# Spread of the early row loads, filler matmuls around the attention block, and later waits for the group-mean constant

A Trainium2 kernel in raw Bass, reviewed for correctness before it was run.

## The reference

~~~python
import numpy as np
import jax
import jax.numpy as jnp
def _softmax(x, axis=-1):
    return jax.nn.softmax(x, axis=axis)
def _gelu(x):
    return jax.nn.gelu(x, approximate=True)
def _silu(x):
    return jax.nn.silu(x)
def _sigmoid(x):
    return jax.nn.sigmoid(x)
def _layernorm(x, axis=-1, eps=1e-05):
    m = jnp.mean(x, axis=axis, keepdims=True)
    v = jnp.var(x, axis=axis, keepdims=True)
    return (x - m) / jnp.sqrt(v + eps)
def _scatter_add(tgt, idx, src, axis=0):
    return tgt.at[idx].add(src)
def _segment_sum(src, seg, n):
    return jax.ops.segment_sum(src, seg, n)
kernel_name = 'mk_conv_preact_d2_conv_nchw256_r2_a3f990'
def setup_inputs(seed: int=0):
    np.random.seed(seed)
    _w = jnp.asarray
    def _rec_inputs():
        import jax
        import jax.numpy as jnp
        _gk = jax.random.key(seed)
        x = -9.26e-05 + 0.9999 * jax.random.normal(jax.random.fold_in(_gk, 1), (4, 128, 96, 96), jnp.float32)
        return x
    x = _rec_inputs()
    def _L0_conv_setup():
        import jax, jax.numpy as jnp
        from jax import lax
        import numpy as np
        DEC_LO = np.array([0.035226291882100656, -0.08544127388224149, -0.13501102001039084, 0.4598775021193313, 0.8068915093133388, 0.3326705529509569], dtype=np.float32)
        DEC_HI = np.array([-0.3326705529509569, 0.8068915093133388, -0.4598775021193313, -0.13501102001039084, 0.08544127388224149, 0.035226291882100656], dtype=np.float32)
        REC_LO = DEC_LO[::-1].copy()
        REC_HI = np.array([0.035226291882100656, 0.08544127388224149, -0.13501102001039084, -0.4598775021193313, 0.8068915093133388, -0.3326705529509569], dtype=np.float32)
        L = 6
        DN = ('NCHW', 'OIHW', 'NCHW')
        H0_A = jnp.asarray(DEC_LO[::-1].copy())
        H1_A = jnp.asarray(DEC_HI[::-1].copy())
        G0_S = jnp.asarray(REC_LO[::-1].copy())
        G1_S = jnp.asarray(REC_HI[::-1].copy())
        def _sep_conv(x, f, axis, stride=1, lhs_dil=1, pad=0):
            C = x.shape[1]
            if axis == 2:
                k = jnp.tile(f.reshape(1, 1, -1, 1), (C, 1, 1, 1))
                strides, dil, padding = ((stride, 1), (lhs_dil, 1), ((pad, pad), (0, 0)))
            else:
                k = jnp.tile(f.reshape(1, 1, 1, -1), (C, 1, 1, 1))
                strides, dil, padding = ((1, stride), (1, lhs_dil), ((0, 0), (pad, pad)))
            return lax.conv_general_dilated(x, k, strides, padding, lhs_dilation=dil, dimension_numbers=DN, feature_group_count=C)
        def _dwt2(x):
            lo = _sep_conv(x, H0_A, 3, stride=2, pad=L - 2)
            hi = _sep_conv(x, H1_A, 3, stride=2, pad=L - 2)
            ll = _sep_conv(lo, H0_A, 2, stride=2, pad=L - 2)
            lh = _sep_conv(lo, H1_A, 2, stride=2, pad=L - 2)
            hl = _sep_conv(hi, H0_A, 2, stride=2, pad=L - 2)
            hh = _sep_conv(hi, H1_A, 2, stride=2, pad=L - 2)
            return (ll, lh, hl, hh)
        def _idwt2(ll, lh, hl, hh):
            lo = _sep_conv(ll, G0_S, 2, lhs_dil=2, pad=1) + _sep_conv(lh, G1_S, 2, lhs_dil=2, pad=1)
            hi = _sep_conv(hl, G0_S, 2, lhs_dil=2, pad=1) + _sep_conv(hh, G1_S, 2, lhs_dil=2, pad=1)
            return _sep_conv(lo, G0_S, 3, lhs_dil=2, pad=1) + _sep_conv(hi, G1_S, 3, lhs_dil=2, pad=1)
        def _dw3x3(x, w):
            return lax.conv_general_dilated(x, w, (1, 1), ((1, 1), (1, 1)), dimension_numbers=DN, feature_group_count=x.shape[1])
        def _ssl(x, conv5_w, conv7_w, conv9_w):
            ll, lh, hl, hh = _dwt2(x)
            return _idwt2(_dw3x3(ll, conv5_w), _dw3x3(lh, conv5_w), _dw3x3(hl, conv7_w), _dw3x3(hh, conv9_w))
        key = jax.random.key(seed)
        ks = jax.random.split(key, 7)
        B, C, H, W, HEADS = (4, 128, 96, 96, 8)
        s = 0.05
        return {'x': jax.random.normal(ks[0], (B, C, H, W), jnp.float32), 'qkv_w': jax.random.normal(ks[1], (2 * C, C), jnp.float32) * s, 'qkv_conv_w': jax.random.normal(ks[2], (2 * C, 1, 3, 3), jnp.float32) * s, 'conv5_w': jax.random.normal(ks[3], (C, 1, 3, 3), jnp.float32) * s, 'conv7_w': jax.random.normal(ks[4], (C, 1, 3, 3), jnp.float32) * s, 'conv9_w': jax.random.normal(ks[5], (C, 1, 3, 3), jnp.float32) * s, 'proj_w': jax.random.normal(ks[6], (C, C), jnp.float32) * s, 'temperature': jnp.ones((1, HEADS, 1, 1), jnp.float32), 'num_heads': HEADS}
    _L0_conv_all = _L0_conv_setup()
    _L0_conv_in = {k: v for k, v in _L0_conv_all.items() if k in ('qkv_w', 'qkv_conv_w', 'conv5_w', 'conv7_w', 'conv9_w', 'proj_w', 'temperature')}
    del _L0_conv_all
    def _L1_conv_setup():
        import jax, jax.numpy as jnp
        import numpy as np
        from jax import lax
        EPS = 1e-05
        @jax.custom_vjp
        def ste_sign(x):
            return jnp.sign(x)
        def _ste_sign_fwd(x):
            return (jnp.sign(x), x)
        def _ste_sign_bwd(res, g):
            x = res
            return (g * (jnp.abs(x) <= 1.0).astype(g.dtype),)
        ste_sign.defvjp(_ste_sign_fwd, _ste_sign_bwd)
        @jax.custom_vjp
        def bin_weight(w):
            alpha = jnp.mean(jnp.abs(w), axis=(1, 2, 3), keepdims=True)
            return jnp.sign(w) * alpha
        def _bw_fwd(w):
            return (bin_weight(w), w)
        def _bw_bwd(res, g):
            w = res
            return (g * (jnp.abs(w) <= 1.0).astype(g.dtype),)
        bin_weight.defvjp(_bw_fwd, _bw_bwd)
        def conv3x3(x, w):
            return lax.conv_general_dilated(x, w, window_strides=(1, 1), padding=((1, 1), (1, 1)), dimension_numbers=('NCHW', 'OIHW', 'NCHW'))
        def batchnorm(x, gamma, beta):
            mean = jnp.mean(x, axis=(0, 2, 3), keepdims=True)
            var = jnp.var(x, axis=(0, 2, 3), keepdims=True)
            xn = (x - mean) * lax.rsqrt(var + EPS)
            return xn * gamma[None, :, None, None] + beta[None, :, None, None]
        key = jax.random.key(seed)
        k1, k2, k3 = jax.random.split(key, 3)
        N, C, H, W = (32, 128, 56, 56)
        return {'x': jax.random.normal(k1, (N, C, H, W), dtype=jnp.float32), 'w1': jax.random.normal(k2, (C, C, 3, 3), dtype=jnp.float32) * 0.05, 'gamma1': jnp.ones((C,), dtype=jnp.float32), 'beta1': jnp.zeros((C,), dtype=jnp.float32), 'w2': jax.random.normal(k3, (C, C, 3, 3), dtype=jnp.float32) * 0.05, 'gamma2': jnp.ones((C,), dtype=jnp.float32), 'beta2': jnp.zeros((C,), dtype=jnp.float32)}
    _L1_conv_all = _L1_conv_setup()
    _L1_conv_in = {k: v for k, v in _L1_conv_all.items() if k in ('w1', 'gamma1', 'beta1', 'w2', 'gamma2', 'beta2')}
    del _L1_conv_all
    return {'x': x, 'L0_conv_qkv_w': _L0_conv_in['qkv_w'], 'L0_conv_qkv_conv_w': _L0_conv_in['qkv_conv_w'], 'L0_conv_conv5_w': _L0_conv_in['conv5_w'], 'L0_conv_conv7_w': _L0_conv_in['conv7_w'], 'L0_conv_conv9_w': _L0_conv_in['conv9_w'], 'L0_conv_proj_w': _L0_conv_in['proj_w'], 'L0_conv_temperature': _L0_conv_in['temperature'], 'L1_conv_w1': _L1_conv_in['w1'], 'L1_conv_gamma1': _L1_conv_in['gamma1'], 'L1_conv_beta1': _L1_conv_in['beta1'], 'L1_conv_w2': _L1_conv_in['w2'], 'L1_conv_gamma2': _L1_conv_in['gamma2'], 'L1_conv_beta2': _L1_conv_in['beta2']}
def reference(x, L0_conv_qkv_w, L0_conv_qkv_conv_w, L0_conv_conv5_w, L0_conv_conv7_w, L0_conv_conv9_w, L0_conv_proj_w, L0_conv_temperature, L1_conv_w1, L1_conv_gamma1, L1_conv_beta1, L1_conv_w2, L1_conv_gamma2, L1_conv_beta2):
    import jax
    import jax.numpy as jnp
    def _L0_conv_ref(x, qkv_w, qkv_conv_w, conv5_w, conv7_w, conv9_w, proj_w, temperature, num_heads):
        import jax, jax.numpy as jnp
        from jax import lax
        import numpy as np
        DEC_LO = np.array([0.035226291882100656, -0.08544127388224149, -0.13501102001039084, 0.4598775021193313, 0.8068915093133388, 0.3326705529509569], dtype=np.float32)
        DEC_HI = np.array([-0.3326705529509569, 0.8068915093133388, -0.4598775021193313, -0.13501102001039084, 0.08544127388224149, 0.035226291882100656], dtype=np.float32)
        REC_LO = DEC_LO[::-1].copy()
        REC_HI = np.array([0.035226291882100656, 0.08544127388224149, -0.13501102001039084, -0.4598775021193313, 0.8068915093133388, -0.3326705529509569], dtype=np.float32)
        L = 6
        DN = ('NCHW', 'OIHW', 'NCHW')
        H0_A = jnp.asarray(DEC_LO[::-1].copy())
        H1_A = jnp.asarray(DEC_HI[::-1].copy())
        G0_S = jnp.asarray(REC_LO[::-1].copy())
        G1_S = jnp.asarray(REC_HI[::-1].copy())
        def _sep_conv(x, f, axis, stride=1, lhs_dil=1, pad=0):
            C = x.shape[1]
            if axis == 2:
                k = jnp.tile(f.reshape(1, 1, -1, 1), (C, 1, 1, 1))
                strides, dil, padding = ((stride, 1), (lhs_dil, 1), ((pad, pad), (0, 0)))
            else:
                k = jnp.tile(f.reshape(1, 1, 1, -1), (C, 1, 1, 1))
                strides, dil, padding = ((1, stride), (1, lhs_dil), ((0, 0), (pad, pad)))
            return lax.conv_general_dilated(x, k, strides, padding, lhs_dilation=dil, dimension_numbers=DN, feature_group_count=C)
        def _dwt2(x):
            lo = _sep_conv(x, H0_A, 3, stride=2, pad=L - 2)
            hi = _sep_conv(x, H1_A, 3, stride=2, pad=L - 2)
            ll = _sep_conv(lo, H0_A, 2, stride=2, pad=L - 2)
            lh = _sep_conv(lo, H1_A, 2, stride=2, pad=L - 2)
            hl = _sep_conv(hi, H0_A, 2, stride=2, pad=L - 2)
            hh = _sep_conv(hi, H1_A, 2, stride=2, pad=L - 2)
            return (ll, lh, hl, hh)
        def _idwt2(ll, lh, hl, hh):
            lo = _sep_conv(ll, G0_S, 2, lhs_dil=2, pad=1) + _sep_conv(lh, G1_S, 2, lhs_dil=2, pad=1)
            hi = _sep_conv(hl, G0_S, 2, lhs_dil=2, pad=1) + _sep_conv(hh, G1_S, 2, lhs_dil=2, pad=1)
            return _sep_conv(lo, G0_S, 3, lhs_dil=2, pad=1) + _sep_conv(hi, G1_S, 3, lhs_dil=2, pad=1)
        def _dw3x3(x, w):
            return lax.conv_general_dilated(x, w, (1, 1), ((1, 1), (1, 1)), dimension_numbers=DN, feature_group_count=x.shape[1])
        def _ssl(x, conv5_w, conv7_w, conv9_w):
            ll, lh, hl, hh = _dwt2(x)
            return _idwt2(_dw3x3(ll, conv5_w), _dw3x3(lh, conv5_w), _dw3x3(hl, conv7_w), _dw3x3(hh, conv9_w))
        b, c, h, w = x.shape
        eps = 1e-12
        kv = jnp.einsum('oc,bchw->bohw', qkv_w, x)
        kv = _dw3x3(kv, qkv_conv_w)
        k, v = jnp.split(kv, 2, axis=1)
        q = _ssl(x, conv5_w, conv7_w, conv9_w)
        d = c // num_heads
        q = q.reshape(b, num_heads, d, h * w)
        k = k.reshape(b, num_heads, d, h * w)
        v = v.reshape(b, num_heads, d, h * w)
        q = q / jnp.maximum(jnp.linalg.norm(q, axis=-1, keepdims=True), eps)
        k = k / jnp.maximum(jnp.linalg.norm(k, axis=-1, keepdims=True), eps)
        attn = jax.nn.softmax(jnp.einsum('bhdn,bhen->bhde', q, k) * temperature, axis=-1)
        out = jnp.einsum('bhde,bhen->bhdn', attn, v).reshape(b, c, h, w)
        return jnp.einsum('oc,bchw->bohw', proj_w, out)
    def _L1_conv_ref(x, w1, gamma1, beta1, w2, gamma2, beta2):
        import jax, jax.numpy as jnp
        import numpy as np
        from jax import lax
        EPS = 1e-05
        @jax.custom_vjp
        def ste_sign(x):
            return jnp.sign(x)
        def _ste_sign_fwd(x):
            return (jnp.sign(x), x)
        def _ste_sign_bwd(res, g):
            x = res
            return (g * (jnp.abs(x) <= 1.0).astype(g.dtype),)
        ste_sign.defvjp(_ste_sign_fwd, _ste_sign_bwd)
        @jax.custom_vjp
        def bin_weight(w):
            alpha = jnp.mean(jnp.abs(w), axis=(1, 2, 3), keepdims=True)
            return jnp.sign(w) * alpha
        def _bw_fwd(w):
            return (bin_weight(w), w)
        def _bw_bwd(res, g):
            w = res
            return (g * (jnp.abs(w) <= 1.0).astype(g.dtype),)
        bin_weight.defvjp(_bw_fwd, _bw_bwd)
        def conv3x3(x, w):
            return lax.conv_general_dilated(x, w, window_strides=(1, 1), padding=((1, 1), (1, 1)), dimension_numbers=('NCHW', 'OIHW', 'NCHW'))
        def batchnorm(x, gamma, beta):
            mean = jnp.mean(x, axis=(0, 2, 3), keepdims=True)
            var = jnp.var(x, axis=(0, 2, 3), keepdims=True)
            xn = (x - mean) * lax.rsqrt(var + EPS)
            return xn * gamma[None, :, None, None] + beta[None, :, None, None]
        identity = x
        out = ste_sign(x)
        out = conv3x3(out, bin_weight(w1))
        out = batchnorm(out, gamma1, beta1)
        out = ste_sign(out)
        out = conv3x3(out, bin_weight(w2))
        out = batchnorm(out, gamma2, beta2)
        return out + identity
    def _gn(v, G=32, eps=1e-05):
        B_, C_, H_, W_ = v.shape
        g = v.reshape(B_, G, C_ // G, H_, W_)
        m = jnp.mean(g, axis=(2, 3, 4), keepdims=True)
        s = jnp.var(g, axis=(2, 3, 4), keepdims=True)
        return ((g - m) / jnp.sqrt(s + eps)).reshape(v.shape)
    def _ln_c(v, eps=1e-06):
        m = jnp.mean(v, axis=1, keepdims=True)
        s = jnp.var(v, axis=1, keepdims=True)
        return (v - m) / jnp.sqrt(s + eps)
    def _ln_t(v, eps=1e-05):
        m = jnp.mean(v, axis=-1, keepdims=True)
        s = jnp.var(v, axis=-1, keepdims=True)
        return (v - m) / jnp.sqrt(s + eps)
    def _to_tokens(v):
        B_, C_, H_, W_ = v.shape
        return v.reshape(B_, C_, H_ * W_).transpose(0, 2, 1)
    def _from_tokens(t, like):
        B_, C_, H_, W_ = like.shape
        return t.transpose(0, 2, 1).reshape(B_, C_, H_, W_)
    x = x + _L0_conv_ref(_gn(x), L0_conv_qkv_w, L0_conv_qkv_conv_w, L0_conv_conv5_w, L0_conv_conv7_w, L0_conv_conv9_w, L0_conv_proj_w, L0_conv_temperature, 8)
    x = x + _L1_conv_ref(_gn(x), L1_conv_w1, L1_conv_gamma1, L1_conv_beta1, L1_conv_w2, L1_conv_gamma2, L1_conv_beta2)
    return x
_drawn_inputs = setup_inputs
def setup_inputs(seed=0):
    import zlib
    import numpy as np
    out = dict(_drawn_inputs(seed))
    spreads = {'L0_conv_temperature': (1.0, 0.2),
     'L1_conv_gamma1': (1.0, 0.2),
     'L1_conv_beta1': (0.0, 0.1),
     'L1_conv_gamma2': (1.0, 0.2),
     'L1_conv_beta2': (0.0, 0.1)}
    factors = {}
    for name, (base, spread) in spreads.items():
        noise = np.random.default_rng([zlib.crc32(name.encode()), seed]).standard_normal(out[name].shape)
        drawn = base * np.exp(spread * noise) if base else spread * noise
        out[name] = jnp.asarray(drawn.astype(out[name].dtype))
    for name, factor in factors.items():
        out[name] = (out[name] * factor).astype(out[name].dtype)
    return out
~~~

## The kernel before

This version passed the check below.

Parts that the change does not touch are left out, as marked.

~~~python
from contextlib import ExitStack
import numpy as np
import concourse.bass as bass
from concourse import mybir
F32 = mybir.dt.float32
F16 = mybir.dt.float16
BF16 = mybir.dt.bfloat16
ALU = mybir.AluOpType
ACT = mybir.ActivationFunctionType
AX = mybir.AxisListType
ds = bass.ds
NIMG, C, H, W = 4, 128, 96, 96
HW = H * W
HEADS = 8
HD = C // HEADS
GC = 4
NG = C // GC
GPH = HD // GC
SB = 50
S2B = 2 * SB
WP = W + 2
ROWS = 4
CH = ROWS * W
NCH = H // ROWS
KT, KPB = 14, 3
NKB = -(-S2B // KT)
KROWS = 3 * 3 * KT
KCOLS = NKB * KT
MT, MPB, RUN = 7, 3, 4
NMB = -(-W // MT)
MROWS = 3 * 6 * MT
MCOLS = NMB * MT
EDGES = (((0, 0), (SB // RUN, SB % RUN)), (((SB - 2) // RUN, (SB - 2) % RUN), ((S2B - 2) // RUN, (S2B - 2) % RUN)))
PADN = WP * WP
SLAB = NIMG * H // NG
GUARD = 1e-30
STORES = 3
STORED = NIMG * 6 // STORES * 16
KEY_ROOM = 8.0
def constants():
# ... lines 41 to 91 left out
    pick = np.tile(np.concatenate([np.eye(2 * HD), 2 * np.eye(2 * HD)], 1), (RUN, 1)).astype(np.float32)
    return {
        "ana": parts(ana), "key_place": key_place, "key_part": key_part, "map_place": map_place, "map_part": map_part,
        "key_diag": np.tile(np.eye(KT, dtype=np.float16), (9, 1)),
        "map_diag": np.tile(np.eye(MT, dtype=np.float16), (18, 1)), "null_cols": null_cols.reshape(-1),
        "group_mean": group_mean, "first_of_group": first_of_group, "pick": pick,
        "copies": np.tile(np.eye(HD, dtype=np.float32), (1, HEADS)),
# ... lines 99 to 101 left out
def small_weight_scale(nc, wait, dst, raw):
    wait(nc.vector.tensor_reduce(dst, raw, AX.X, ALU.max, apply_absolute_value=True))
    wait(nc.vector.tensor_scalar(dst, dst, GUARD, None, ALU.max))
EARLY = {"xraw": (H, 2 * GC * NIMG * W, F32), "kt": (H, 2 * GC * NIMG * 2 * WP, F16), "ana": (H, 2 * S2B, F16),
# ... lines 106 to 118 left out
ATTENTION = {"gram": (2 * HD * RUN, HEADS * NIMG * 4 * HD), "gcor": (HD, HEADS * NIMG * HD), None: (0, 512),
             "pick": (2 * HD * RUN, 4 * HD), "eye": (HD, HD), "proj_t": (C, C), "qtaps": (HD, HEADS * 27),
             "kmax": (HD, HEADS * HD), "temp": (HD, HEADS), "copies": (HD, C), "own_head": (C, HEADS)}
def attention_tiles(p):
    tiles, at = {}, 0
    for name, (rows, n) in ATTENTION.items():
        tiles[name] = p["x_first"][0:rows, at:at + n] if rows else None
        at += n
    return tiles
def load_x_rows(sp, d, early, im, i, slot, signal):
    raw = early["xraw"].rearrange("h (s n) -> h s n", s=2)
    sp.dma_start(raw[:, slot, im * GC * W:(im + 1) * GC * W].rearrange("h (c w) -> h c w", c=GC),
                 d["x_rows"][:, im, ds(i * GC, GC), :]).then_inc(signal, 16)
def load_key_rows(sp, d, early, im, i, slot, signal):
    kt = early["kt"].rearrange("h (s c n) -> h s c n", s=2, c=GC * NIMG)
    sp.dma_start(kt[:, slot, im * GC:(im + 1) * GC, :], d["keys_rows"][:, im, ds(i * GC, GC), :]).then_inc(signal, 16)
def block_stats_and_projections(nc, d, p):
    with ExitStack() as ctx:
        def sb(name, shape, dt=F32):
            return ctx.enter_context(nc.sbuf_tensor(name, shape, dt))
        def sem(name):
            return ctx.enter_context(nc.semaphore(name))
        QCH = 4
        NPC = NCH // QCH
        NBUF = STORES
        NBK = 6
        THIRD = HW // 3
        STATS = 18
        x = sb("b1_x", [C, NIMG - 1, HW])
        khl = sb("b1_khl", [C, NBUF, QCH * ROWS, 2, WP], F16)
        vout = sb("b1_vout", [C, NBUF, QCH * ROWS, WP])
        zero = sb("b1_zero", [C, WP])
# ... lines 151 to 168 left out
        psum_k = [ctx.enter_context(nc.psum_tensor(f"b1_pk{i}", [C, 512], F32)) for i in range(NBK)]
        psum_s = ctx.enter_context(nc.psum_tensor("b1_ps", [C, 512], F32))
        psum_t = ctx.enter_context(nc.psum_tensor("b1_pt", [C, 512], F32))
# ... lines 172 to 197 left out
        MEAN_SUM, VAR_SUM, ROOT, BIAS = 22, 30, 36, 47
        SPREAD = 12
# ... lines 200 to 207 left out
        def _(sp):
# ... lines 209 to 220 left out
            for n in range(NIMG * NPC):
                b, piece = n // NPC, n % NPC
                sp.wait_ge(s_lo, QCH * (n + 1))
                sp.dma_start(d["keys_c"][:, b, piece * QCH * ROWS * 2 * WP:(piece + 1) * QCH * ROWS * 2 * WP],
                             khl[:, n % NBUF, :, :, :].rearrange("p r s c -> p (r s c)")).then_inc(s_st[0][n % NBUF], 16)
                if n == NPC:
                    sp.wait_ge(s_ready, 1)
                    sp.dma_start(d["key_unscale"], key_unscale[:]).then_inc(s_us, 16)
                    sp.wait_ge(s_hi, 2 * NCH)
                    early = early_tiles(p)
                    for name in ("ana", "map_place", "key_place", "map_diag", "key_diag"):
                        sp.dma_start(early[name], d[name]).then_inc(p["s_c"], 16)
                    sp.dma_start(early["vtaps"], d["value_taps"]).then_inc(p["s_c"], 16)
                    sp.dma_start(early["null_cols"], d["null_cols"].partition_broadcast(W)).then_inc(p["s_c"], 16)
                    for i in range(2):
                        for im in range(NIMG):
                            load_x_rows(sp, d, early, im, i, i, p["s_xin"][i])
                if n == (NIMG - 1) * NPC:
                    for s_one in s_st[0]:
                        sp.wait_ge(s_one, (NIMG - 1) * NPC // NBUF * 16)
                    for i in range(2):
                        for im in range(NIMG - 1):
                            load_key_rows(sp, d, early, im, i, i, p["s_kin"][i])
            sp.wait_ge(s_us, 16)
        @block.gpsimd
        def _(pool):
            nc.gpsimd.memset(khl[:], 0.0).then_inc(s_pad, 1)
            pool.wait_ge(s_x[0][2], 16)
            for b in range(1, NIMG):
# ... lines 250 to 257 left out
            G = nc.gpsimd
# ... lines 259 to 271 left out
        def _(dve):
            count = [0]
            V = nc.vector
# ... lines 275 to 337 left out
            for b in range(NIMG):
                for k in range(2 * NCH):
# ... lines 340 to 344 left out
                    dve.wait_ge(s_hi, g + 1)
                    slot = (b * NPC + piece) % NBUF
                    high, low = (khl[:, slot, pos * ROWS:(pos + 1) * ROWS, q, 1:1 + W] for q in range(2))
                    V.scalar_tensor_tensor(low, psum_k[g % NBK][:, 0:CH].rearrange("p (r c) -> p r c", c=W),
# ... lines 349 to 400 left out
        def _(pe):
            def group_sum(b, which):
                pe.wait_ge(s_mean, b * 2 + which + 1)
                src = mv[:, 0:1] if which == 0 else col[:, 2:3]
                nc.tensor.matmul(psum_s[:, 0:1], gmean[:], src, start=True, stop=True).then_inc(s_var, 1)
            def image_bias(b):
                pe.wait_ge(s_wb, b + 1)
# ... lines 408 to 411 left out
            nc.tensor.matmul(psum_t[:, 0:3 * C], ones[:], placed[:].rearrange("p a c -> p (a c)"),
                             start=True, stop=True).then_inc(s_rsum, 1)
            group_sum(0, 0)
            group_sum(0, 1)
            image_bias(0)
            for b in range(NIMG):
                for k in range(2 * NCH):
# ... lines 419 to 425 left out
                    elif k == SPREAD:
                        pe.wait_ge(s_spread, 1)
                        nc.tensor.matmul(psum_t[:, 0:2 * NIMG * NG], ones[:], spread[:].rearrange("p a b g -> p (a b g)"),
                                         start=True, stop=True).then_inc(s_rsum, 1)
                    if g >= NBK:
                        old_b, old_k = (g - NBK) // (2 * NCH), (g - NBK) % (2 * NCH)
# ... lines 432 to 436 left out
                    nc.tensor.matmul(psum_k[g % NBK][:, 0:CH], w_image[:, b % 2, v, :], image(b)[:, at:at + CH],
                                     start=True, stop=True).then_inc(s_mm, 1)
def block_grams(nc, d, p):
    with ExitStack() as ctx:
        def sb(name, shape, dt=F32):
            return ctx.enter_context(nc.sbuf_tensor(name, shape, dt))
        def sem(name):
            return ctx.enter_context(nc.semaphore(name))
        CI = GC * NIMG
        NM = GC * 6
# ... lines 447 to 467 left out
        NB = 5
        HALF = SLAB // 2
        bank = [ctx.enter_context(nc.psum_tensor(f"b2_bank{i}", [C, 512], F32)) for i in range(NB)]
        gbank = ctx.enter_context(nc.psum_tensor("b2_gram", [C, 512], F32))
        vsum = ctx.enter_context(nc.psum_tensor("b2_value_sum", [C, 2, 512], F32))
# ... lines 473 to 495 left out
        NTK = -(-NKB // KPB)
        NTM = -(-NMB // MPB)
        SLOTS = (
# ... lines 499 to 503 left out
        NO_TAP = (2, 4, 6, 9, 12, 14, 16, 18)
        TAPS = 6
        NORMALISE, HIGH_X = (4, 6, 7, 8), (10, 12)
        FIRST_TAP, PRODUCTS = (1, 11), (2, 5, 13, 16)
        LAG = {"s1": 0, "kg": 0, "u": 1}
# ... lines 509 to 520 left out
        J = len(jobs)
# ... lines 522 to 525 left out
        LEAD = NTK + NTM
        MID, FIRST, LAST = "mid", "first", "last"
# ... lines 528 to 537 left out
        GPARTS = NIMG // 2 + 1
        GST = 16 * (RUN + 1)
        LOAD = 16 * NIMG
        PAIR = 2 * GPH
        PEEL = GPH
        def vhalf(slot, half):
            return vacc[:, slot % 2, half * HALF * W:(half + 1) * HALF * W]
        LOOPS = (NG - 2 * GPH) // PAIR
        assert PEEL + LOOPS * PAIR + GPH == NG
        TAIL = LEAD + (NG - 1) * J + count(J - 1, LAST)
        block = ctx.enter_context(nc.Block())
        @block.sync
        def _(sp):
# ... lines 551 to 578 left out
            def store_gram(head):
# ... lines 580 to 582 left out
                for r in range(RUN):
                    rows = slice(r * 2 * HD, (r + 1) * 2 * HD)
                    sp.dma_start(grams[rows, ds(head * (NIMG * 4 * HD), NIMG * 4 * HD)].rearrange("f (b e) -> f b e", b=NIMG),
                                 gout[r::RUN, :, r, :]).then_inc(s_gst, 16)
                sp.dma_start(nulls[:, ds(head * (NIMG * HD), NIMG * HD)], gcor[:]).then_inc(s_gst, 16)
            late = attention_tiles(p)
# ... lines 589 to 615 left out
            for slot in range(2):
                sp.wait_ge(s_xin[slot], NG // 2 * LOAD)
                sp.wait_ge(s_kin[slot], NG // 2 * LOAD)
                sp.wait_ge(s_vin[slot], NG // 2 * 16)
                sp.wait_ge(s_vst[slot], NG // 2 * 16 + 16)
        @block.gpsimd
        def _(pool):
# ... lines 623 to 635 left out
            ESTEPS = 4 + 4 + 2
# ... lines 637 to 682 left out
            def body(k, i, how, head=None):
# ... lines 684 to 691 left out
                if how != LAST:
                    for n in range(2):
                        low_x(i + 1, (k + 1) % 2, n)
                        add_product(i + 1, (k + 1) % 2, 0, n)
            pool.wait_ge(s_c, 7 * 16)
            spread_taps(0, 0)
            for t in ya:
# ... lines 699 to 737 left out
        PIECES = [{0: 9, 1: 9, 2: 9, 3: 8, 4: 8, 5: 7}, {6: 4, 7: 7, 8: 7, 9: 7, 10: 7, 11: 9, 12: 9}]
        COPY_AT, NULL_AT = [6, 13, 14], 13
# ... lines 740 to 744 left out
        def _(act):
            act.wait_ge(s_c, 7 * 16)
            def normalise(i, slot, loads, im):
                if im == 0:
                    act.wait_ge(s_xin[slot], loads * LOAD)
                piece = xraw[:, slot, im * GC * W:(im + 1) * GC * W]
                nc.scalar.activation(piece, piece, ACT.Identity,
# ... lines 752 to 771 left out
            def copy_gram(head, e, gbank=gbank):
# ... lines 773 to 780 left out
                ins.then_inc(s_gout, 1)
            def body(k, i, pairs, how, gram=None):
                for n, (kind, c, old) in enumerate(jobs):
                    if n in NORMALISE and how != LAST:
# ... lines 785 to 803 left out
            for m, (kind, j) in enumerate(lead):
                if m in (1, 2):
                    high_x(0, 0, m - 1)
                act.wait_ge(s_pe, m + 1)
                nc.scalar.copy(*built(kind, j, 0, 0, bank[m % NB])).then_inc(s_hi, 1)
            first_tap(0, 0, 1)
            for t in (1, 2):
# ... lines 811 to 828 left out
        def _(dve):
            for k in range(2):
                dve.sem_inc(s_vst[k], 16)
            dve.sem_inc(s_gst, GST)
            dve.wait_ge(s_c, 7 * 16)
            def tap(k, i, m, last):
                slot, half, t = k % 2, m // TAPS, m % TAPS + 3
# ... lines 836 to 878 left out
        def _(pe):
            pe.wait_ge(s_c, 7 * 16)
            def three(out, w_hi, w_lo, m_hi, m_lo, first, last):
                nc.tensor.matmul(out, w_hi, m_hi, start=first, stop=False)
# ... lines 883 to 892 left out
            def run(n, k):
                kind, c, old = jobs[n]
                b = bank[n % NB]
                slot = (k - old) % 2
                ring = c % 2
                if kind == "s1":
                    for im in range(NIMG):
                        ins = three(b[0:W, im * S2B:(im + 1) * S2B], xh[0][:, slot, im, c, :], xh[1][:, slot, im, c, :],
                                    ana[:, 0:S2B], ana[:, S2B:], True, True)
                elif kind == "kg":
                    for im in range(NIMG):
# ... lines 904 to 918 left out
            def gram_part(head, parity, e, first, last, gbank=gbank, alone=False):
                if first == 0 and not alone:
                    pe.wait_ge(s_gout, head * GPARTS + (e + 1))
                for n, (im, blk) in list(enumerate(units[e]))[first:last]:
                    half = im % 2 * (4 * HD * RUN)
                    f = feat[:, parity, im, blk, :, :].rearrange("w f r -> w (f r)")
                    ins = nc.tensor.matmul(gbank[:, half:half + 4 * HD * RUN], f[:, 0:2 * HD * RUN], f,
                                           start=(blk == 0), stop=(blk == S2B // RUN - 1))
                    if n == len(units[e]) - 1:
                        ins.then_inc(s_gram, 1)
            def gram_null(head, gbank=gbank, alone=False):
# ... lines 930 to 932 left out
                for im in range(NIMG):
                    for a in range(4):
                        f = enull[:, a, im * HD:(im + 1) * HD]
                        ins = nc.tensor.matmul(gbank[0:HD, im * HD:(im + 1) * HD], f, f, start=(a == 0), stop=(a == 3))
                ins.then_inc(s_gram, 1)
            before = {"u": "s1"}
            def body(k, i, pairs, how, gram=None):
                reached = [-J]
                def need(m):
# ... lines 942 to 947 left out
                for n, (kind, c, old) in enumerate(jobs):
                    if active(n, how):
# ... lines 950 to 963 left out
                        if kind in builds:
                            if c == 0:
                                pe.wait_ge(s_rk if kind == "tk" else s_rm, i + 2)
                            build(kind, c, bank[n % NB], (k + 1) % 2)
                        else:
                            run(n, k)
                    if gram is None and n in row_end:
                        for _ in range(7):
                            nc.tensor.matmul(gbank[:, 0:4 * HD * RUN], map_place[:, 0:2 * HD * RUN], map_place[:, 0:4 * HD * RUN],
                                             start=True, stop=True)
                    if gram is not None and n in row_end:
                        piece, parity = chunk(k, n), (k // GPH - 1) % 2
                        if piece == 0:
                            need(at["u", GC - 1])
                        for e, counts in enumerate(PIECES):
                            if piece in counts:
                                done = sum(many for other, many in counts.items() if other < piece)
                                gram_part(gram, parity, e, done, done + counts[piece])
                        if piece == NULL_AT:
                            gram_null(gram)
            pe.sem_inc(s_gram, GPARTS)
            pe.wait_ge(s_rm, 1)
            pe.wait_ge(s_rk, 1)
            for m, (kind, j) in enumerate(lead):
                if m >= NB:
                    pe.wait_ge(s_dve, m - NB + 1)
                build(kind, j, bank[m % NB], 0)
            pe.wait_ge(s_dve, LEAD)
            body(0, 0, 0, FIRST)
# ... lines 993 to 995 left out
                body(i, i, 0, MID)
            for hh in range(LOOPS):
                for k in range(PAIR):
                    body(PEEL + k, hh * PAIR + (PEEL + k), hh * (PAIR // 2), MID, hh * 2 + k // GPH)
            for i in range(NG - GPH, NG):
                body(i, i, 0, LAST if i + 1 == NG else MID, HEADS - 2)
            pe.wait_ge(s_dve, TAIL)
            run(at["u", GC - 1], NG)
            pe.wait_ge(s_dve, TAIL + 1)
            for e in range(GPARTS - 1):
                gram_part(HEADS - 1, (HEADS - 1) % 2, e, 0, len(units[e]), last_banks[e], e > 0)
            gram_null(HEADS - 1, last_banks[GPARTS - 1], True)
def block_attention(nc, d, p):
    with ExitStack() as ctx:
        def sb(name, shape, dt=F32):
            return ctx.enter_context(nc.sbuf_tensor(name, shape, dt))
        def sem(name):
            return ctx.enter_context(nc.semaphore(name))
        HI = HEADS * NIMG
        tiles = attention_tiles(p)
        pick, eye, proj_t, temp, copies = (tiles[n] for n in ("pick", "eye", "proj_t", "temp", "copies"))
        gram = tiles["gram"].rearrange("p (n k e) -> p n k e", k=4, e=HD)
        gcor = tiles["gcor"].rearrange("p (n e) -> p n e", e=HD)
        qtaps = tiles["qtaps"].rearrange("p (h t) -> p h t", h=HEADS)
        kmax = tiles["kmax"].rearrange("p (h e) -> p h e", h=HEADS)
        ones = sb("b3_ones", [HD, HD])
        krow = sb("b3_krow", [HD, HI, HD])
# ... lines 1023 to 1025 left out
        nt = sb("b3_nt", [HD, 2, HI])
        scale = sb("b3_scale", [HD, 2, HEADS])
        att = sb("b3_att", [HD, HI, HD])
        red = sb("b3_red", [HD, HI])
        abd = sb("b3_abd", [C, NIMG, C])
        w_t = [sb(f"b3_w{k}t", [C, 9 * C]) for k in (1, 2)]
        w_n = [sb(f"b3_w{k}n", [C, 9 * C]) for k in (1, 2)]
        pq = ctx.enter_context(nc.psum_tensor("b3_pq", [C, 512], F32))
        ps = ctx.enter_context(nc.psum_tensor("b3_ps", [C, 512], F32))
        pk = ctx.enter_context(nc.psum_tensor("b3_pk", [C, 512], F32))
        pn = ctx.enter_context(nc.psum_tensor("b3_pn", [C, 512], F32))
        pp = ctx.enter_context(nc.psum_tensor("b3_pp", [C, 512], F32))
        s_in, s_g, s_gst = p["s_in"], p["s_g"], p["s_gst"]
        s_win = sem("b3_sign_weights_in")
        s_v = sem("b3_dve_step")
        s_p = sem("b3_pe_step")
        s_a = sem("b3_act_step")
        s_go = sem("b3_for_pe")
        s_ga = sem("b3_for_act")
        GRAMS_IN = 16 * (RUN + 1) * (HEADS + 1)
        block = ctx.enter_context(nc.Block())
        @block.sync
        def _(sp):
            large = [(w_t[0][:], d["w1_t"]), (w_t[1][:], d["w2_t"]), (w_n[0][:], d["w1"]), (w_n[1][:], d["w2"]),
                     (p["gamma"][:, 0:1], d["gamma1"]), (p["gamma"][:, 1:2], d["gamma2"]),
# ... lines 1051 to 1059 left out
        NSMALL, NLARGE = 8, 8
        @block.vector
        def _(dve):
# ... lines 1063 to 1067 left out
            V = nc.vector
            step(V.memset(ones[:], 1.0))
            dve.wait_ge(s_in, NSMALL * 16)
            step(V.tensor_reduce(scale[:, 0, :], qtaps[:], AX.X, ALU.max, apply_absolute_value=True))
            step(V.tensor_scalar(scale[:, 0, :], scale[:, 0, :], GUARD, None, ALU.max))
            step(V.tensor_tensor(kmax[:], kmax[:], eye[:].unsqueeze(1).broadcast_to([HD, HEADS, HD]), ALU.mult))
# ... lines 1074 to 1113 left out
            def alpha(k):
                step(V.tensor_reduce(p["alpha"][:, k:k + 1], w_n[k][:], AX.X, ALU.add, apply_absolute_value=True))
                step(V.tensor_scalar(p["alpha"][:, k:k + 1], p["alpha"][:, k:k + 1], 1.0 / (9 * C), None, ALU.mult))
            dve.wait_ge(s_win, NLARGE * 16)
            alpha(0)
            dve.wait_ge(s_p, 4)
            step(V.tensor_tensor(abd[:].rearrange("p i (h e) -> p h i e", h=HEADS),
                                 pq[:].rearrange("p (h i e) -> p h i e", h=HEADS, i=NIMG),
                                 tiles["own_head"].unsqueeze(2).unsqueeze(3).broadcast_to([C, HEADS, NIMG, HD]), ALU.mult))
            dve.sem_inc(s_go, 1)
            alpha(1)
# ... lines 1125 to 1127 left out
        def _(act):
            act.wait_ge(s_ga, 1)
            nc.scalar.activation(n1[:], n2[:], ACT.Sqrt).then_inc(s_a, 1)
            act.wait_ge(s_ga, 2)
            nc.scalar.activation(att[:], att[:], ACT.Exp).then_inc(s_a, 1)
            act.wait_ge(s_win, NLARGE * 16)
            for k in range(2):
                nc.scalar.activation(p["wsign"][k][:], w_t[k][:], ACT.Sign)
        @block.tensor
        def _(pe):
            pe.wait_ge(s_in, NSMALL * 16)
            pe.wait_ge(s_g, 32)
            pe.wait_ge(s_gst, GRAMS_IN)
            def rows(bank, sel, one, two, last, stop=True):
                out = bank[0:HD, 0:HI * HD].rearrange("p (n e) -> p n e", e=HD)
                nc.tensor.matmul(out, pick[:, sel:sel + HD], gram[:, :, one, :], start=True, stop=False)
                return nc.tensor.matmul(out, pick[:, last:last + HD], gram[:, :, two, :], start=False, stop=stop)
            rows(pq, 0, 0, 2, 2 * HD)
            rows(pk, HD, 1, 3, 3 * HD).then_inc(s_p, 1)
            rows(ps, 0, 1, 3, 0, False)
            for n in range(HI):
                ins = nc.tensor.matmul(ps[0:HD, n * HD:(n + 1) * HD], gram[:, n, 2, :], pick[:, HD:2 * HD],
                                       start=False, stop=(n == HI - 1))
            ins.then_inc(s_p, 1)
            pe.wait_ge(s_go, 1)
            nc.tensor.matmul(pn[0:HD, 0:HI * HD], ones[:], krow[:].rearrange("p n e -> p (n e)"),
                             start=True, stop=True).then_inc(s_p, 1)
            pe.wait_ge(s_go, 2)
            nc.tensor.matmul(pq[:, 0:HI * HD], copies[:], att[:].rearrange("p n e -> p (n e)"), start=True, stop=True).then_inc(s_p, 1)
            pe.wait_ge(s_go, 3)
            for im in range(NIMG):
                ins = nc.tensor.matmul(pp[:, im * C:(im + 1) * C], abd[:, im, :], proj_t[:], start=True, stop=True)
            ins.then_inc(s_p, 1)
def block_convolutions(nc, d, p):
    with ExitStack() as ctx:
        def sb(name, shape, dt=F32):
            return ctx.enter_context(nc.sbuf_tensor(name, shape, dt))
        def sem(name):
            return ctx.enter_context(nc.semaphore(name))
        xs = p["xs"]
        y23 = p["x_first"][:].bitcast(F16)
        v0 = p["y01"][:].rearrange("p b n -> p (b n)").bitcast(F32)
        def y_of(b):
            return p["y01"][:, b, :] if b < 2 else y23[:, (b - 2) * HW:(b - 1) * HW]
        sg = sb("b4_sign", [C, PADN], BF16)
        VP, VSLOTS = 2, 3
        vs = sb("b4_values", [C, VSLOTS, VP * CH])
        NPC = 8
        FQ = HW // NPC
        back = sb("b4_back", [C, 5, FQ])
        NR = 8
        NP = H // NR
# ... lines 1180 to 1191 left out
        RC = VSLOTS * VP
        RND = NCH // RC
        NBK = 3
        pbank = [ctx.enter_context(nc.psum_tensor(f"b4_proj_bank{i}", [C, 512], F32)) for i in range(NBK)]
        cbank = [ctx.enter_context(nc.psum_tensor(f"b4_conv_bank{i}", [C, 512], F32)) for i in range(NBK)]
        psum_g = [ctx.enter_context(nc.psum_tensor(f"b4_group_{n}", [C, 512], F32)) for n in ("mean", "var")]
        s_c = sem("b4_constants_in")
        s_z = sem("b4_pads_zeroed")
        s_v = [sem(f"b4_values_in{k}") for k in range(VSLOTS)]
# ... lines 1201 to 1215 left out
        s_fo = sem("b4_out_ready")
        s_back = [sem(f"b4_x1_back{k}") for k in range(2 * NPC)]
        s_out = [sem(f"b4_out_stored{k}") for k in range(NPC * NIMG)]
        s_carry = sem("b4_wait_carrier")
        X1_STATS = [NCH + b * 2 * NCH - (RC if b else 0) for b in range(NIMG)]
        pieces = [(2, NPC - 1)] + [(2, q) for q in range(NPC - 1)] + [(b, q) for b in (3, 0, 1) for q in range(NPC)]
        NT = 4
        t_of = [sg[:].bitcast(F32)[:, n * FQ:(n + 1) * FQ] for n in range(NT)]
        flat_vs = vs[:].rearrange("p a n -> p (a n)")
        early = {(0, q): back[:, q, :] for q in range(5)}
        early.update({(0, 5 + n): flat_vs[:, n * FQ:(n + 1) * FQ] for n in range(2)})
        def x1_of(b, q):
            return early.get((b, q), xs[:, b % 2, q * FQ:(q + 1) * FQ])
        late = [(b, q) for b in range(2) for q in range(NPC) if (b, q) not in early]
        def padded(t):
            return t.rearrange("p (r c) -> p r c", c=WP)
        block = ctx.enter_context(nc.Block())
        @block.sync
        def _(sp):
            sp.dma_start(gmean[:], d["group_mean"]).then_inc(s_c, 16)
            def load(start, k):
                sp.dma_start(vs[:, k, :], d["values"][:, start]).then_inc(s_v[k], 16)
# ... lines 1238 to 1250 left out
        def _(pool):
# ... lines 1252 to 1273 left out
            for b, q in list(early) + late:
                if (b, q) in late:
                    pool.wait_ge(s_out[pieces.index((b + 2, q))], 16)
                pool.dma_start(x1_of(b, q), d["x1"][:, b, q * FQ:(q + 1) * FQ]).then_inc(s_back[b * NPC + q], 16)
        @block.scalar
        def _(act):
# ... lines 1280 to 1350 left out
        def _(dve):
            V = nc.vector
# ... lines 1353 to 1391 left out
                mean, var_y = (mv[:, NIMG + which, k:k + 1] for k in range(2))
                c = [col[:, which, k:k + 1] for k in range(6)]
                step(V.bn_aggr(mv[:, NIMG + which, :], bny[:].rearrange("p a b -> p (a b)")))
                step(V.tensor_tensor(c[0], al, al, ALU.mult))
                step(V.tensor_tensor(c[0], c[0], var_y, ALU.mult))
                step(V.tensor_scalar(c[3], c[0], 1e-5, None, ALU.add))
                inverse_root(1 if which == 0 else 3, c[3], c[4], c[5])
                step(V.scalar_tensor_tensor(ab[:, which, 0:1], c[4], ga, al, ALU.mult, ALU.mult))
                step(V.tensor_tensor(c[1], mean, ab[:, which, 0:1], ALU.mult))
                step(V.tensor_tensor(ab[:, which, 1:2], be, c[1], ALU.subtract))
            dve.sem_inc(s_x1, NBK)
            dve.sem_inc(s_y, NBK)
            dve.wait_ge(s_c, 16)
            for half in range(2):
                dve.wait_ge(p["s_x0"][half], 16)
                with dve.Fori(half * RND // 2, (half + 1) * RND // 2) as r:
                    for k in range(RC):
                        add_x(0, r, k)
                        if k:
                            x1_stats(0, r, k - 1)
                    x1_stats(0, r, RC - 1)
            aggregate(0)
            center(0)
            for b in range(NIMG - 1):
                dve.wait_ge(s_x[b], RND * 16)
# ... lines 1417 to 1446 left out
            dve.wait_ge(s_bn, 3 * NIMG * NCH)
            batch_norm(1)
            step(V.tensor_scalar(cb[:], nmr1[:], ab[:, 1, 1:2], None, ALU.add))
            dve.sem_inc(s_ready, 1)
            for n, (b, q) in enumerate(pieces):
                if b < 2:
                    dve.wait_ge(s_back[b * NPC + q], 16)
                dve.wait_ge(s_t, n + 1)
                V.scalar_tensor_tensor(x1_of(b, q), x1_of(b, q), r1[:, b:b + 1], t_of[n % NT],
                                       ALU.mult, ALU.add).then_inc(s_fo, 1)
        @block.tensor
        def _(pe):
            pe.wait_ge(s_c, 16)
            def group_mean(b):
                pe.wait_ge(s_gsum, b + 1)
                nc.tensor.matmul(psum_g[0][:, b:b + 1], gmean[:], mv[:, b, 0:1], start=True, stop=True).then_inc(s_grp, 1)
            def project(b, r, k):
                pe.wait_ge(s_x1, r * RC + (b * NCH + k + 1))
                if b == 0:
                    values = v0[:, ds(r * (RC * CH) + k * CH, CH)]
                else:
                    values = vs[:, k // VP, (k % VP) * CH:(k % VP + 1) * CH]
                    if k % VP == 0:
                        pe.wait_ge(s_v[k // VP], r * 16 + ((b - 1) * RND + 1) * 16)
                nc.tensor.matmul(pbank[k % NBK][:, 0:CH], p["pa_t"][:, b * C:(b + 1) * C], values,
                                 start=True, stop=True).then_inc(s_pm, 1)
            def sign_conv(nth, r, k):
                pe.wait_ge(s_y, r * RC + (nth * NCH + k + 1))
# ... lines 1475 to 1478 left out
                    pe.wait_ge(s_sg, r * (RC * ROWS // NR) + (nth * NP + rows))
                for t in range(9):
                    ins = nc.tensor.matmul(cbank[k % NBK][:, 0:CH].rearrange("p (r c) -> p r c", c=W),
                                           p["wsign"][nth // NIMG][:, t * C:(t + 1) * C],
                                           padded(sg[:])[:, ds(r * (RC * ROWS) + (k * ROWS + t // 3), ROWS), t % 3:t % 3 + W],
                                           start=(t == 0), stop=(t == 8))
                ins.then_inc(s_cm, 1)
            for half in range(2):
                pe.wait_ge(p["s_v0"][half], 16)
                with pe.Fori(half * RND // 2, (half + 1) * RND // 2) as r:
                    for k in range(RC):
                        project(0, r, k)
            group_mean(0)
            for b in range(NIMG - 1):
                for k in range(RC):
                    project(b + 1, 0, k)
                with pe.Fori(0, RND - 1) as r:
                    for k in range(RC):
                        sign_conv(b, r, k)
                        project(b + 1, r + 1, k)
                for k in range(RC):
                    sign_conv(b, RND - 1, k)
                    if k == 1:
                        group_mean(b + 1)
            for nth in range(NIMG - 1, 2 * NIMG):
# ... lines 1504 to 1508 left out
                if nth == NIMG - 1:
                    pe.wait_ge(s_gsum, NIMG + 1)
                    nc.tensor.matmul(psum_g[1][:, 0:NIMG], gmean[:], var[:, 0, :], start=True, stop=True).then_inc(s_grp, 1)
def build(nc, a, out):
    def scratch(name, shape, dt=F32):
        return nc.dram_tensor(name, shape, dt, kind="Internal").ap()
    d = dict(a)
    keys = scratch("keys_scratch", (NIMG, C, H, 2 * WP), F16)
    d["vpad"] = scratch("value_projection_scratch", (C, NIMG * PADN))
    d["values"] = scratch("values_scratch", (C, NIMG * HW))
# ... lines 1519 to 1525 left out
    with ExitStack() as ctx:
        def sb(name, shape, dt=F32):
            return ctx.enter_context(nc.sbuf_tensor(name, shape, dt))
# ... lines 1529 to 1531 left out
        p["s_g"], p["s_in"], p["s_gst"] = (ctx.enter_context(nc.semaphore(n)) for n in ("gram_in", "attention_in", "gram_stored"))
        p["s_v0"] = [ctx.enter_context(nc.semaphore(f"first_values_in{k}")) for k in range(2)]
        p["s_x0"] = [ctx.enter_context(nc.semaphore(f"first_image_in{k}")) for k in range(2)]
        with ExitStack() as two:
            p["row_stats"] = two.enter_context(nc.sbuf_tensor("row_stats", [C, 2 * NIMG * NG], F32))
            p["kparts"] = two.enter_context(nc.sbuf_tensor("kparts", [KROWS, C * 3], F16))
            p["mparts"] = two.enter_context(nc.sbuf_tensor("mparts", [MROWS, C * 6], F16))
            p["vtaps"] = two.enter_context(nc.sbuf_tensor("value_taps", [C, 9], F32))
            p["null_cols"] = two.enter_context(nc.sbuf_tensor("null_cols", [W, 16], F32))
            p["s_st"] = [[two.enter_context(nc.semaphore(f"{n}_stored{k}")) for k in range(STORES)] for n in ("keys", "values")]
            p["s_c"] = two.enter_context(nc.semaphore("gram_constants_in"))
            p["s_xin"] = [two.enter_context(nc.semaphore(f"gram_x_rows_in{k}")) for k in range(2)]
            p["s_kin"] = [two.enter_context(nc.semaphore(f"gram_key_rows_in{k}")) for k in range(2)]
            with ExitStack() as one:
                for n, shape in (("kraw", [KROWS, C * 3]), ("qraw", [MROWS, C * 6]), ("kscale", [KROWS, C]), ("qscale", [MROWS, C]),
                                 ("qpart", [MROWS, 2]), ("kpart", [KROWS, 2])):
                    p[n] = one.enter_context(nc.sbuf_tensor(n, shape, F32))
                p["khi"] = one.enter_context(nc.sbuf_tensor("khi", [KROWS, C * 3], F16))
                p["qhi"] = one.enter_context(nc.sbuf_tensor("qhi", [MROWS, C * 6], F16))
                block_stats_and_projections(nc, d, p)
            d["gram"] = scratch("gram_scratch", (2 * HD * RUN, HEADS * NIMG * 4 * HD))
            d["gcor"] = scratch("gram_null_scratch", (HD, HEADS * NIMG * HD))
            block_grams(nc, d, p)
        p["wsign"] = [sb(f"wsign{k}", [C, 9 * C], BF16) for k in (1, 2)]
        p["pa_t"] = sb("pa_t", [C, NIMG * C])
        p["xs"] = sb("xs", [C, 2, HW])
        p["y01"] = sb("y_first", [C, 2, HW], F16)
        block_attention(nc, d, p)
        block_convolutions(nc, d, p)
def kernel(x, L0_conv_qkv_w, L0_conv_qkv_conv_w, L0_conv_conv5_w, L0_conv_conv7_w, L0_conv_conv9_w,
# ... lines 1562 to 1565 left out
    A = np.asarray
# ... lines 1567 to 1569 left out
    arrays = {
        "x": A(x), "wk": qkv[:C], "wk_t": qkv[:C].T, "wv_t": qkv[C:].T,
        "key_taps": taps[:C].reshape(C, 9),
        "key_taps_by_row": np.tile(np.repeat(taps[:C].transpose(1, 0, 2).reshape(3, -1), KT, axis=0), (3, 1)),
        "value_taps": taps[C:].reshape(C, 9),
        "query_taps_flat": np.concatenate([t.reshape(C, 9) for t in (c5, c7, c9)], 1).reshape(-1),
        "query_taps_by_row": np.tile(np.repeat(by_row.transpose(0, 4, 1, 2, 3).reshape(6, -1), MT, axis=0), (3, 1)),
# ... lines 1577 to 1585 left out
    for name, v in arrays.items():
        v = np.ascontiguousarray(v)
        ins[f"in_{name}"] = v
        aps[name] = nc.dram_tensor(f"in_{name}", v.shape, mybir.dt.from_np(v.dtype), kind="ExternalInput").ap()
    out = nc.dram_tensor("out", (NIMG, C, H, W), F32, kind="ExternalOutput").ap()
# ... lines 1591 to 1594 left out
~~~

## The change

The change removes stalls at the block boundaries. The eight loads of x rows for the gram stage are issued one per key store instead of in one burst. The tensor engine gets throwaway matmuls at the end of the gram block and inside the attention block, into banks nobody reads, so that its clock stays at full rate while it waits for the other engines. In the convolution block the wait for the group-mean matrix moves to just before its first use, and the vector engine no longer waits for it.

~~~diff
--- before.py
+++ after.py
@@ -231,11 +231,11 @@
                     for name in ("ana", "map_place", "key_place", "map_diag", "key_diag"):
                         sp.dma_start(early[name], d[name]).then_inc(p["s_c"], 16)
                     sp.dma_start(early["vtaps"], d["value_taps"]).then_inc(p["s_c"], 16)
                     sp.dma_start(early["null_cols"], d["null_cols"].partition_broadcast(W)).then_inc(p["s_c"], 16)
-                    for i in range(2):
-                        for im in range(NIMG):
-                            load_x_rows(sp, d, early, im, i, i, p["s_xin"][i])
+                if NPC < n <= NPC + 2 * NIMG:
+                    i, im = divmod(n - NPC - 1, NIMG)
+                    load_x_rows(sp, d, early, im, i, i, p["s_xin"][i])
                 if n == (NIMG - 1) * NPC:
                     for s_one in s_st[0]:
                         sp.wait_ge(s_one, (NIMG - 1) * NPC // NBUF * 16)
                     for i in range(2):
@@ -1004,8 +1004,11 @@
             pe.wait_ge(s_dve, TAIL + 1)
             for e in range(GPARTS - 1):
                 gram_part(HEADS - 1, (HEADS - 1) % 2, e, 0, len(units[e]), last_banks[e], e > 0)
             gram_null(HEADS - 1, last_banks[GPARTS - 1], True)
+            for _ in range(34):
+                nc.tensor.matmul(bank[4][:, 0:4 * HD * RUN], map_place[:, 0:2 * HD * RUN], map_place[:, 0:4 * HD * RUN],
+                                 start=True, stop=True)
 def block_attention(nc, d, p):
     with ExitStack() as ctx:
         def sb(name, shape, dt=F32):
             return ctx.enter_context(nc.sbuf_tensor(name, shape, dt))
@@ -1034,8 +1037,9 @@
         ps = ctx.enter_context(nc.psum_tensor("b3_ps", [C, 512], F32))
         pk = ctx.enter_context(nc.psum_tensor("b3_pk", [C, 512], F32))
         pn = ctx.enter_context(nc.psum_tensor("b3_pn", [C, 512], F32))
         pp = ctx.enter_context(nc.psum_tensor("b3_pp", [C, 512], F32))
+        unused = ctx.enter_context(nc.psum_tensor("b3_unused", [C, 512], F32))
         s_in, s_g, s_gst = p["s_in"], p["s_g"], p["s_gst"]
         s_win = sem("b3_sign_weights_in")
         s_v = sem("b3_dve_step")
         s_p = sem("b3_pe_step")
@@ -1137,8 +1141,13 @@
         def _(pe):
             pe.wait_ge(s_in, NSMALL * 16)
             pe.wait_ge(s_g, 32)
             pe.wait_ge(s_gst, GRAMS_IN)
+            def keep_busy(many):
+                tile = tiles["gram"][:, 0:2 * HD * RUN].bitcast(F16)
+                for _ in range(many):
+                    nc.tensor.matmul(unused[:, 0:4 * HD * RUN], tile[:, 0:2 * HD * RUN], tile[:, 0:4 * HD * RUN],
+                                     start=True, stop=True)
             def rows(bank, sel, one, two, last, stop=True):
                 out = bank[0:HD, 0:HI * HD].rearrange("p (n e) -> p n e", e=HD)
                 nc.tensor.matmul(out, pick[:, sel:sel + HD], gram[:, :, one, :], start=True, stop=False)
                 return nc.tensor.matmul(out, pick[:, last:last + HD], gram[:, :, two, :], start=False, stop=stop)
@@ -1148,11 +1157,13 @@
             for n in range(HI):
                 ins = nc.tensor.matmul(ps[0:HD, n * HD:(n + 1) * HD], gram[:, n, 2, :], pick[:, HD:2 * HD],
                                        start=False, stop=(n == HI - 1))
             ins.then_inc(s_p, 1)
+            keep_busy(24)
             pe.wait_ge(s_go, 1)
             nc.tensor.matmul(pn[0:HD, 0:HI * HD], ones[:], krow[:].rearrange("p n e -> p (n e)"),
                              start=True, stop=True).then_inc(s_p, 1)
+            keep_busy(34)
             pe.wait_ge(s_go, 2)
             nc.tensor.matmul(pq[:, 0:HI * HD], copies[:], att[:].rearrange("p n e -> p (n e)"), start=True, stop=True).then_inc(s_p, 1)
             pe.wait_ge(s_go, 3)
             for im in range(NIMG):
@@ -1400,9 +1411,8 @@
                 step(V.tensor_tensor(c[1], mean, ab[:, which, 0:1], ALU.mult))
                 step(V.tensor_tensor(ab[:, which, 1:2], be, c[1], ALU.subtract))
             dve.sem_inc(s_x1, NBK)
             dve.sem_inc(s_y, NBK)
-            dve.wait_ge(s_c, 16)
             for half in range(2):
                 dve.wait_ge(p["s_x0"][half], 16)
                 with dve.Fori(half * RND // 2, (half + 1) * RND // 2) as r:
                     for k in range(RC):
@@ -1455,9 +1465,8 @@
                 V.scalar_tensor_tensor(x1_of(b, q), x1_of(b, q), r1[:, b:b + 1], t_of[n % NT],
                                        ALU.mult, ALU.add).then_inc(s_fo, 1)
         @block.tensor
         def _(pe):
-            pe.wait_ge(s_c, 16)
             def group_mean(b):
                 pe.wait_ge(s_gsum, b + 1)
                 nc.tensor.matmul(psum_g[0][:, b:b + 1], gmean[:], mv[:, b, 0:1], start=True, stop=True).then_inc(s_grp, 1)
             def project(b, r, k):
@@ -1487,8 +1496,9 @@
                 pe.wait_ge(p["s_v0"][half], 16)
                 with pe.Fori(half * RND // 2, (half + 1) * RND // 2) as r:
                     for k in range(RC):
                         project(0, r, k)
+            pe.wait_ge(s_c, 16)
             group_mean(0)
             for b in range(NIMG - 1):
                 for k in range(RC):
                     project(b + 1, 0, k)
~~~

## The check

The check is the build for the chip, then a run in the instruction-level simulator with its race detector on. The run must end, and the outputs must be finite and agree with the reference within bounds. The ways it can end:

A. it passes
B. a data race: two accesses to the same memory (SBUF, PSUM or DRAM) that nothing orders, a PSUM bank conflict among them
C. a semaphore race: a wait that different increments can meet, or an increment or clear that is not ordered with a wait and can change what the wait sees
D. deadlock or hang: instructions wait on each other for ever, whether the build finds the cycle, the simulator stops, or the run times out
E. NaN or inf turns up in an output or on the way
F. wrong values: finite, but they differ from the reference by more than the check allows
G. a read of memory that was never written or still holds another tile's data, or an access out of bounds
H. the build refuses the kernel: no space, an operand or instruction that the hardware rules do not allow, or a check of the builder such as low-precision accumulation
I. the chip stops the program with an error

## The review, before the run

**Row loads.** `NPC` is 24 / 4 = 6, so `NPC < n <= NPC + 2 * NIMG` covers n = 7..14. `divmod(n - NPC - 1, NIMG)` gives slots 0 and 1 with images 0..3, each once.
- `early` is bound at n = 6, after `sp.wait_ge(s_hi, 2 * NCH)`, so the overlaid first image is still released before any load.
- Each slot's semaphore still gets 4 × 16 = `LOAD`. All loads precede the key loads at n = 18, and no wait was added. Safe.

**`s_c` in the convolution block.** The DMA shown on it loads `gmean`, and the users shown are the `psum_g` matmuls on PE.
- `project` reads `pa_t` and the values, not `gmean`, and the new wait stands before `group_mean(0)`.
- The DVE code shown never reads `gmean`. Its loads of `x` are still guarded, by `p["s_x0"]` for the first image and by `s_x` for the others. Safe.

**Tail of the gram block.** There are 34 matmuls into `bank[4]`.
- They follow `pe.wait_ge(s_dve, TAIL + 1)`, which should cover the last evacuation of the five ring banks.
- The operands are slices of `map_place`, real F16 data already used by the older filler. The 128 stationary and 256 moving columns fit the bank.
- Late attention loads overlay `x_first`. `gram`, `gcor` and the gap fill words 0..3071, which is exactly `xraw` (2·4·4·96 = 3072). The rest ends at word 3768, inside `kt`, which runs to 6208. If the tiles are laid out in the order `EARLY` lists them, `map_place` lies beyond that and is not overwritten.
- The remaining risk is that `last_banks`, which is not shown, contains `bank[4]`. ACT would then copy a gram while PE overwrites it.
- No semaphore follows these matmuls in this block; the block's closing barrier orders them. The `wsign` activations already rely on it.

**Bank in the attention block.** `unused` is the sixth bank of eight. Nothing else reads or writes it, so there is no PSUM conflict. PE has waited for `s_g` and `s_gst`, so the gram tile has been written. Nothing is signalled, so the `s_p` counts are unchanged.

**Operands of `keep_busy`: least trust.** The line is `tile = tiles["gram"][:, 0:2 * HD * RUN].bitcast(F16)`.
- The shapes work: 128 FP32 words per partition become 256 halves, and the slices 0:128 and 0:256 fit.
- The contents do not. `gram` holds FP32 dot products, and the bitcast reinterprets bits instead of converting.
- The upper half of each word is harmless. Its five F16 exponent bits are the top five of the FP32 exponent, which are not all ones at ordinary magnitudes.
- The lower half is the low 16 mantissa bits, close to random in an accumulated sum. Its F16 exponent field is 31 with chance about 1/32, and that encodes NaN, or rarely Inf.
- The operand has 128 × 128 = 16384 lower halves, so about 512 are non-finite.
- Half of the 128 stationary columns are lower halves. Each is a sum over 128 partitions and escapes with chance (31/32)^128, about 1.7%. The moving side spoils its own lower-half columns the same way.
- Roughly three quarters of the outputs in `unused` are therefore NaN from the first matmul of `keep_busy(24)`.

The NaN cannot reach `out`: the bank is never read, and the next block's matmuls start with `start=True`. A check on final outputs alone would pass. A simulator that requires finite values from each instruction stops at this first filler. The gram-block filler avoids this because `map_place` is genuine F16 data. A zeroed or real F16 operand would close it here too.

**Build.** Bitcasting a column slice halves the element size on a partition-strided pattern with a contiguous inner run and an aligned start. The F16 tiles in `x_first` need something similar, so refusal is unlikely.

**Numerics.** Real results are untouched.

Chances: A 22%, B 6%, C 1%, D 1%, E 63%, F 1%, G 2%, H 3%, I 1%.

Forecast: E.

## The result

The version produced NaN or inf.

~~~text
NonfiniteError: x_first has 242 nan elements, 1.47705078125%
~~~

## The repair

A later version passed the same check. Against the failing version:

~~~diff
--- before.py
+++ after.py
@@ -1137,19 +1137,19 @@
             act.wait_ge(s_win, NLARGE * 16)
             for k in range(2):
                 nc.scalar.activation(p["wsign"][k][:], w_t[k][:], ACT.Sign)
         @block.tensor
         def _(pe):
             pe.wait_ge(s_in, NSMALL * 16)
             pe.wait_ge(s_g, 32)
             pe.wait_ge(s_gst, GRAMS_IN)
             def keep_busy(many):
-                tile = tiles["gram"][:, 0:2 * HD * RUN].bitcast(F16)
+                tile = copies[:].bitcast(F16)
                 for _ in range(many):
                     nc.tensor.matmul(unused[:, 0:4 * HD * RUN], tile[:, 0:2 * HD * RUN], tile[:, 0:4 * HD * RUN],
                                      start=True, stop=True)
             def rows(bank, sel, one, two, last, stop=True):
                 out = bank[0:HD, 0:HI * HD].rearrange("p (n e) -> p n e", e=HD)
                 nc.tensor.matmul(out, pick[:, sel:sel + HD], gram[:, :, one, :], start=True, stop=False)
                 return nc.tensor.matmul(out, pick[:, last:last + HD], gram[:, :, two, :], start=False, stop=stop)
             rows(pq, 0, 0, 2, 2 * HD)
             rows(pk, HD, 1, 3, 3 * HD).then_inc(s_p, 1)
~~~

## Why

The fault is the operand of the new filler matmuls in `block_attention`: `tile = tiles["gram"][:, 0:2 * HD * RUN].bitcast(F16)`. `gram` holds FP32 dot products. The bitcast changes no bits, so each word is read as two F16 numbers that have nothing to do with its value.

An F16 number is NaN or Inf when its five exponent bits are all ones.

- **Upper half of a word.** Those five bits are the top five exponent bits of the FP32 value. They are all ones only for magnitudes of 2^121 and up, which these sums do not reach.
- **Lower half of a word.** Those five bits are mantissa bits. If they are close to random, 1 in 32 patterns is non-finite, and nearly all of those are NaN: 2046 of 65536 patterns, against 2 for Inf.

The message fits this arithmetic. 242 elements are 1.47705078125% of 16384, and 16384 = 128 × 128. That is the size of the stationary slice `tile[:, 0:2 * HD * RUN]`, since 2·16·4 = 128 columns on 128 partitions. The moving slice has 128 × 256 = 32768 elements and does not match. Half of the 16384, that is 8192, are lower halves, and 8192 × 2046 / 65536 is about 256 expected NaN. The spread of such a count is about 16, so 242 is ordinary.

The tensor named is `x_first`, where `attention_tiles` places `gram`, and not `b3_unused`. The checker therefore objected to what the matmul reads. What it would have written to PSUM did not enter into it.

In PE order, the FP32 matmuls of `rows` and the loop over `HI` read the same memory first, as finite FP32. Then comes `keep_busy(24)`. Every matmul of `keep_busy` uses the same operand, and `gram` is not seen to change, so the first one already meets the NaN.

The repair changes one line, to `tile = copies[:].bitcast(F16)`. `copies` is `np.tile(np.eye(HD, dtype=np.float32), (1, HEADS))`, so its words are 0.0 and 1.0. The word 0x3F800000 splits into the F16 patterns 0x3F80, which is 1.875, and 0x0000. Every half is finite, and so is every product. The tile is 16 partitions by 256 halves, so the two column slices still fit and the output still covers 128 partitions. Only the contraction shrinks from 128 rows to 16. The wait `pe.wait_ge(s_in, NSMALL * 16)` stands ahead of it: of the ten named tiles in `ATTENTION`, the eight besides `gram` and `gcor` match `NSMALL`.

This cures the fault, because the fillers no longer read `gram` as F16, and every half of `copies` is finite.

The rest of the change has nothing to do with it. The spread row loads, the 34 matmuls at the end of `block_grams`, the extra bank `unused` and the moved and removed waits on `s_c` all remain in the version that passed. The tail filler reads `map_place`, which probably lies inside `x_first` too (`early_tiles` is not shown), but that filler is unchanged in the passing version, so it is not the source.

The evidence does not settle whether 16 rows keep the tensor engine's clock up as well as 128 would; no timing is shown.

## On a chip

By the code, the wrong numbers would stay in the bank `unused`, which nothing reads, and every later matmul group shown opens with `start=True`. The Trainium skill's PSUM page says that such a first matmul overwrites the old data, so by the code shown the NaN would not reach `out`. No chip run is shown.

## The review in hindsight

The review named the line and the letter. The deciding step was to read the bitcast bit by bit: "The lower half is the low 16 mantissa bits, close to random in an accumulated sum," with a non-finite chance of about 1/32. It also saw that nothing downstream reads the bank, and so put the failure at the instruction and not at `out`.

One count needs care. "The operand has 128 × 128 = 16384 lower halves, so about 512 are non-finite" is right for the whole tile, which is the 256-column moving slice. The stationary slice has 8192 lower halves, about 256 non-finite, and the tool's 242 of 16384 elements fits that slice.

The review also worked out how much of `unused` would turn NaN. The message names `x_first`, so the check met the NaN on the read.

Its view that the gram-block fillers read genuine F16 data and avoid this fault held: the matmuls on `map_place` remain in the version that passed.

## What to carry to other kernels

A bitcast from FP32 to F16 keeps bits and not values, so about one in 32 low halves of FP32 data whose low mantissa bits are close to random is NaN or Inf. When a matmul is added only to keep an engine busy, check its operands for finiteness as carefully as real ones: the simulator stopped on the operand although nothing reads the result. Look for a tile whose bit patterns are known to be finite in the type read, such as a constant of zeros and ones, and check that a wait for its load stands ahead of the filler and that nothing overwrites it while the filler runs.
